# Relational layer's one-hot tiles moved from VectorE to ScalarE, link preparation run straight through, and the soft passes' iota row read from a PSUM copy

A Trainium2 kernel in raw Bass, reviewed for correctness before it was run.

## The reference

~~~python
import numpy as np
import jax
import jax.numpy as jnp
def _softmax(x, axis=-1):
    return jax.nn.softmax(x, axis=axis)
def _gelu(x):
    return jax.nn.gelu(x, approximate=True)
def _silu(x):
    return jax.nn.silu(x)
def _sigmoid(x):
    return jax.nn.sigmoid(x)
def _layernorm(x, axis=-1, eps=1e-05):
    m = jnp.mean(x, axis=axis, keepdims=True)
    v = jnp.var(x, axis=axis, keepdims=True)
    return (x - m) / jnp.sqrt(v + eps)
def _scatter_add(tgt, idx, src, axis=0):
    return tgt.at[idx].add(src)
def _segment_sum(src, seg, n):
    return jax.ops.segment_sum(src, seg, n)
kernel_name = 'mk_gnn_preln_d4_gnn_r32_447097'
def setup_inputs(seed: int=0):
    np.random.seed(seed)
    _w = jnp.asarray
    def _rec_inputs():
        import jax
        import jax.numpy as jnp
        _gk = jax.random.key(seed)
        x = -0.000202 + 1 * jax.random.normal(jax.random.fold_in(_gk, 1), (3125, 128), jnp.float32)
        src = jax.random.randint(jax.random.fold_in(_gk, 2), (100000,), 0, 3125, jnp.int32)
        dst = jnp.minimum((3125 * jax.random.uniform(jax.random.fold_in(_gk, 3), (100000,)) ** 2.0).astype(jnp.int32), 99999)
        _o = jnp.argsort(dst, stable=True)
        src = src[_o]
        dst = dst[_o]
        edge_attr_32 = 0.000196303 + 1.00016 * jax.random.normal(jax.random.fold_in(_gk, 12), (100000, 32), jnp.float32)
        edge_type_8 = jax.random.randint(jax.random.fold_in(_gk, 14), (100000,), 0, 8, jnp.int32)
        edge_weight = jax.random.uniform(jax.random.fold_in(_gk, 15), (100000,), jnp.float32, 0.0, 0.999999)
        return (x, src, dst, edge_attr_32, edge_type_8, edge_weight)
    x, src, dst, edge_attr_32, edge_type_8, edge_weight = _rec_inputs()
    def _L0_gnn_setup():
        import jax, jax.numpy as jnp
        import numpy as np
        N, F, H, E = (50000, 128, 128, 25000)
        BN_EPS = 1e-05
        key = jax.random.key(seed)
        k1, k2, k3, k4, k5, k6 = jax.random.split(key, 6)
        return {'feature': jax.random.normal(k1, (N, F), dtype=jnp.float32), 'weight': jax.random.normal(k2, (F, H), dtype=jnp.float32) * (1.0 / np.sqrt(H)), 'bias': jax.random.normal(k3, (H,), dtype=jnp.float32) * (1.0 / np.sqrt(H)), 'bn_gamma': jnp.ones((H,), dtype=jnp.float32), 'bn_beta': jnp.zeros((H,), dtype=jnp.float32), 'edge_weight': jax.random.uniform(k4, (E,), dtype=jnp.float32), 'edge_row': jax.random.randint(k5, (E,), 0, N, dtype=jnp.int32), 'edge_col': jax.random.randint(k6, (E,), 0, N, dtype=jnp.int32)}
    _L0_gnn_all = _L0_gnn_setup()
    _L0_gnn_in = {k: v for k, v in _L0_gnn_all.items() if k in ('weight', 'bias', 'bn_gamma', 'bn_beta')}
    del _L0_gnn_all
    def _L1_gnn_setup():
        import jax, jax.numpy as jnp
        import numpy as np
        N_NODES = 50000
        N_EDGES = 25000
        IN_FEAT = 128
        OUT_FEAT = 128
        NUM_REL = 8
        key = jax.random.key(seed)
        k_h, k_w, k_s, k_d, k_r = jax.random.split(key, 5)
        h = jax.random.normal(k_h, (N_NODES, IN_FEAT), dtype=jnp.float32)
        gain = float(np.sqrt(2.0))
        bound = gain * float(np.sqrt(6.0 / (IN_FEAT + OUT_FEAT)))
        weight = jax.random.uniform(k_w, (NUM_REL, IN_FEAT, OUT_FEAT), dtype=jnp.float32, minval=-bound, maxval=bound)
        src = jax.random.randint(k_s, (N_EDGES,), 0, N_NODES, dtype=jnp.int64)
        dst = jax.random.randint(k_d, (N_EDGES,), 0, N_NODES, dtype=jnp.int64)
        rel = jax.random.randint(k_r, (N_EDGES,), 0, NUM_REL, dtype=jnp.int64)
        return {'h': h, 'weight': weight, 'src': src, 'dst': dst, 'rel': rel}
    _L1_gnn_all = _L1_gnn_setup()
    _L1_gnn_in = {k: v for k, v in _L1_gnn_all.items() if k in ('weight',)}
    del _L1_gnn_all
    def _L2_gnn_setup():
        import jax, jax.numpy as jnp
        import numpy as np
        N_NODES = 50000
        N_EDGES = 18750
        CHANNELS = 128
        HEADS = 8
        key = jax.random.key(seed)
        k1, k2, k3 = jax.random.split(key, 3)
        x = jax.random.normal(k1, (N_NODES, CHANNELS), dtype=jnp.float32)
        edge_index = jax.random.randint(k2, (2, N_EDGES), 0, N_NODES, dtype=jnp.int32)
        att = jax.random.normal(k3, (HEADS, 2 * (CHANNELS // HEADS)), dtype=jnp.float32)
        return {'x': x, 'edge_index': edge_index, 'att': att}
    _L2_gnn_all = _L2_gnn_setup()
    _L2_gnn_in = {k: v for k, v in _L2_gnn_all.items() if k in ('att',)}
    del _L2_gnn_all
    def _L3_gnn_setup():
        import jax, jax.numpy as jnp
        import numpy as np
        N_NODES = 50000
        N_EDGES = 25000
        IN_F = 128
        OUT_F = 128
        HEADS = 8
        HEAD_DIM = OUT_F // HEADS
        EDGE_F = 32
        key = jax.random.key(seed)
        ks = jax.random.split(key, 14)
        s = lambda fan_in: 1.0 / np.sqrt(fan_in)
        return {'node_features': jax.random.normal(ks[0], (N_NODES, IN_F), jnp.float32), 'edge_index': jax.random.randint(ks[1], (2, N_EDGES), 0, N_NODES, jnp.int64), 'edge_features': jax.random.normal(ks[2], (N_EDGES, EDGE_F), jnp.float32), 'Wq': jax.random.uniform(ks[3], (IN_F, OUT_F), jnp.float32, -s(IN_F), s(IN_F)), 'bq': jnp.zeros((OUT_F,), jnp.float32), 'Wk': jax.random.uniform(ks[4], (IN_F, OUT_F), jnp.float32, -s(IN_F), s(IN_F)), 'bk': jnp.zeros((OUT_F,), jnp.float32), 'Wv': jax.random.uniform(ks[5], (IN_F, OUT_F), jnp.float32, -s(IN_F), s(IN_F)), 'bv': jnp.zeros((OUT_F,), jnp.float32), 'We': jax.random.uniform(ks[6], (EDGE_F, HEADS), jnp.float32, -s(EDGE_F), s(EDGE_F)), 'be': jnp.zeros((HEADS,), jnp.float32), 'Wo': jax.random.uniform(ks[7], (OUT_F, OUT_F), jnp.float32, -s(OUT_F), s(OUT_F)), 'bo': jnp.zeros((OUT_F,), jnp.float32)}
    _L3_gnn_all = _L3_gnn_setup()
    _L3_gnn_in = {k: v for k, v in _L3_gnn_all.items() if k in ('Wq', 'bq', 'Wk', 'bk', 'Wv', 'bv', 'We', 'be', 'Wo', 'bo')}
    del _L3_gnn_all
    return {'x': x, 'src': src, 'dst': dst, 'edge_attr_32': edge_attr_32, 'edge_type_8': edge_type_8, 'edge_weight': edge_weight, 'L0_gnn_weight': _L0_gnn_in['weight'], 'L0_gnn_bias': _L0_gnn_in['bias'], 'L0_gnn_bn_gamma': _L0_gnn_in['bn_gamma'], 'L0_gnn_bn_beta': _L0_gnn_in['bn_beta'], 'L1_gnn_weight': _L1_gnn_in['weight'], 'L2_gnn_att': _L2_gnn_in['att'], 'L3_gnn_Wq': _L3_gnn_in['Wq'], 'L3_gnn_bq': _L3_gnn_in['bq'], 'L3_gnn_Wk': _L3_gnn_in['Wk'], 'L3_gnn_bk': _L3_gnn_in['bk'], 'L3_gnn_Wv': _L3_gnn_in['Wv'], 'L3_gnn_bv': _L3_gnn_in['bv'], 'L3_gnn_We': _L3_gnn_in['We'], 'L3_gnn_be': _L3_gnn_in['be'], 'L3_gnn_Wo': _L3_gnn_in['Wo'], 'L3_gnn_bo': _L3_gnn_in['bo']}
def reference(x, src, dst, edge_attr_32, edge_type_8, edge_weight, L0_gnn_weight, L0_gnn_bias, L0_gnn_bn_gamma, L0_gnn_bn_beta, L1_gnn_weight, L2_gnn_att, L3_gnn_Wq, L3_gnn_bq, L3_gnn_Wk, L3_gnn_bk, L3_gnn_Wv, L3_gnn_bv, L3_gnn_We, L3_gnn_be, L3_gnn_Wo, L3_gnn_bo):
    import jax
    import jax.numpy as jnp
    def _L0_gnn_ref(feature, weight, bias, bn_gamma, bn_beta, edge_weight, edge_row, edge_col):
        import jax, jax.numpy as jnp
        import numpy as np
        N, F, H, E = (50000, 128, 128, 25000)
        BN_EPS = 1e-05
        xw = feature @ weight
        msgs = edge_weight[:, None] * xw[edge_col]
        agg = jax.ops.segment_sum(msgs, edge_row, num_segments=feature.shape[0])
        new_feature = agg + bias
        mean = jnp.mean(new_feature, axis=0)
        var = jnp.var(new_feature, axis=0)
        new_feature = (new_feature - mean) * jax.lax.rsqrt(var + BN_EPS) * bn_gamma + bn_beta
        new_feature = jax.nn.relu(new_feature)
        return feature + new_feature
    def _L1_gnn_ref(h, weight, src, dst, rel):
        import jax, jax.numpy as jnp
        import numpy as np
        N_NODES = 50000
        N_EDGES = 25000
        IN_FEAT = 128
        OUT_FEAT = 128
        NUM_REL = 8
        n_nodes = h.shape[0]
        hw = jnp.einsum('ni,rio->nro', h, weight)
        msg = hw[src, rel]
        out = jax.ops.segment_sum(msg, dst, num_segments=n_nodes)
        return out
    def _L2_gnn_ref(x, edge_index, att):
        import jax, jax.numpy as jnp
        import numpy as np
        N_NODES = 50000
        N_EDGES = 18750
        CHANNELS = 128
        HEADS = 8
        src, dst = (edge_index[0], edge_index[1])
        n = x.shape[0]
        h = att.shape[0]
        d = att.shape[1] // 2
        x_src = x[src].reshape(-1, h, d)
        x_dst = x[dst].reshape(-1, h, d)
        a_src, a_dst = (att[:, :d], att[:, d:])
        alpha = jnp.einsum('ehd,hd->eh', x_src, a_src) + jnp.einsum('ehd,hd->eh', x_dst, a_dst)
        alpha = jnp.where(alpha >= 0, alpha, 0.2 * alpha)
        seg_max = jax.ops.segment_max(alpha, dst, num_segments=n)
        seg_max = jnp.maximum(seg_max, 0.0)
        alpha = jnp.exp(alpha - seg_max[dst])
        seg_sum = jax.ops.segment_sum(alpha, dst, num_segments=n)
        alpha = alpha / jnp.maximum(seg_sum[dst], 1e-10)
        weighted = x_src * alpha[..., None]
        out = jax.ops.segment_sum(weighted, dst, num_segments=n)
        return out.reshape(n, -1)
    def _L3_gnn_ref(node_features, edge_index, edge_features, Wq, bq, Wk, bk, Wv, bv, We, be, Wo, bo):
        import jax, jax.numpy as jnp
        import numpy as np
        N_NODES = 50000
        N_EDGES = 25000
        IN_F = 128
        OUT_F = 128
        HEADS = 8
        HEAD_DIM = OUT_F // HEADS
        EDGE_F = 32
        n_nodes = node_features.shape[0]
        n_edges = edge_index.shape[1]
        sources, targets = (edge_index[0], edge_index[1])
        scale = HEAD_DIM ** (-0.5)
        Q = (node_features @ Wq + bq).reshape(n_nodes, HEADS, HEAD_DIM)
        K = (node_features @ Wk + bk).reshape(n_nodes, HEADS, HEAD_DIM)
        V = (node_features @ Wv + bv).reshape(n_nodes, HEADS, HEAD_DIM)
        Q_t = Q[targets]
        K_s = K[sources]
        V_s = V[sources]
        scores = jnp.sum(Q_t * K_s, axis=-1) * scale
        scores = scores + (edge_features @ We + be)
        max_s = jax.ops.segment_max(scores, targets, num_segments=n_nodes)
        scores = scores - max_s[targets]
        exp_s = jnp.exp(scores)
        denom = jax.ops.segment_sum(exp_s, targets, num_segments=n_nodes) + 1e-10
        probs = exp_s / denom[targets]
        weighted_V = probs[:, :, None] * V_s
        aggregated = jax.ops.segment_sum(weighted_V.reshape(n_edges, -1), targets, num_segments=n_nodes)
        return aggregated @ Wo + bo
    edge_index = jnp.stack([src, dst])
    h = jnp.maximum(_layernorm(x, axis=-1), 0.0)
    x = x + _L0_gnn_ref(h, L0_gnn_weight, L0_gnn_bias, L0_gnn_bn_gamma, L0_gnn_bn_beta, edge_weight, src, dst)
    h = jnp.maximum(_layernorm(x, axis=-1), 0.0)
    x = x + _L1_gnn_ref(h, L1_gnn_weight, src, dst, edge_type_8)
    h = jnp.maximum(_layernorm(x, axis=-1), 0.0)
    x = x + _L2_gnn_ref(h, edge_index, L2_gnn_att)
    h = jnp.maximum(_layernorm(x, axis=-1), 0.0)
    x = x + _L3_gnn_ref(h, edge_index, edge_attr_32, L3_gnn_Wq, L3_gnn_bq, L3_gnn_Wk, L3_gnn_bk, L3_gnn_Wv, L3_gnn_bv, L3_gnn_We, L3_gnn_be, L3_gnn_Wo, L3_gnn_bo)
    return x
_drawn_inputs = setup_inputs
def setup_inputs(seed=0):
    import zlib
    import numpy as np
    out = dict(_drawn_inputs(seed))
    spreads = {'L0_gnn_bn_gamma': (1.0, 0.2),
     'L0_gnn_bn_beta': (0.0, 0.1),
     'L3_gnn_bq': (0.0, 0.8),
     'L3_gnn_bk': (0.0, 0.8),
     'L3_gnn_bv': (0.0, 0.8),
     'L3_gnn_be': (0.0, 0.8),
     'L3_gnn_bo': (0.0, 0.8)}
    factors = {'edge_attr_32': 8.0,
     'L0_gnn_bias': 8.0,
     'L3_gnn_Wq': 8.0,
     'L3_gnn_Wk': 8.0,
     'L3_gnn_Wv': 3.835,
     'L3_gnn_We': 8.0,
     'L3_gnn_Wo': 3.94}
    for name, (base, spread) in spreads.items():
        noise = np.random.default_rng([zlib.crc32(name.encode()), seed]).standard_normal(out[name].shape)
        drawn = base * np.exp(spread * noise) if base else spread * noise
        out[name] = jnp.asarray(drawn.astype(out[name].dtype))
    for name, factor in factors.items():
        out[name] = (out[name] * factor).astype(out[name].dtype)
    return out
~~~

## The kernel before

This version passed the check below.

Parts that the change does not touch are left out, as marked.

~~~python
import concourse.bass as bass
from concourse import mybir
from contextlib import ExitStack
F32 = mybir.dt.float32
BF16 = mybir.dt.bfloat16
I32 = mybir.dt.int32
ALU = mybir.AluOpType
ACT = mybir.ActivationFunctionType
AXX = mybir.AxisListType.X
ENG = mybir.EngineType
P = 128
N = 3125
F = 128
E = 100000
EF = 32
NREL = 8
HEADS = 8
HD = F // HEADS
NB = -(-N // P)
NBX = NB + 1
NLAST = N - (NB - 1) * P
NLAST16 = 48
EP = 125
EP16 = 112
EC = E // EP
REC = 16
D_, S_, T_, W_, POS_, EE_ = 0, 1, 2, 3, 4, 8
NKEY = 64
PADKEY = NKEY * NKEY - 1
BODY = 16
QUAD = 4
HALF = 8
T = -(-(E // P + 1 + NB) // BODY) * BODY
BODIES = T // BODY
FL = P + 1
CE = BODIES * FL
BIG = 1e30
LN_EPS = 1e-5
ATT = 16
ATT_BUFS = 5
ATT_STEPS = 2 * ATT_BUFS
ATT_ROUNDS = EC // ATT // ATT_STEPS
GROUPS = P * EC // P
MG_T = E // P
TC = -(-T // P)
MSG = F + 1
PLACES = P * T
NQ = T // QUAD
NH = T // HALF
T_FULL = -(-(E // P + 1 + NB - 1) // HALF) * HALF
NQ_FULL = T_FULL // QUAD
NH_FULL = T_FULL // HALF
RING = 6
SPAN = RING * HALF
QUADS = SPAN // QUAD
DEEP = 4
HOTS = 8
TURNED = 5
TURN_AHEAD = 3
ENDS = 6
AHEAD = 3
ROUNDS = T // SPAN
CHUNKS = SPAN // BODY
SETS = -(-BODIES // QUAD)
N_BASES = BODIES * (QUAD + 1)
REL_BUFS = 7
SET_AT = 4
END_AT = SET_AT + 4 * SETS + 4
LATER = REL_BUFS + 1
N_FIRST = 1 + QUAD
N_CONSTS = 5 + 7 + 1 + 2 * HEADS
assert EP * EC == E and EC % (2 * ATT * ATT_BUFS) == 0 and NB % 2 == 1 and T * REC * 4 <= 56 * 1024
assert SPAN * 2 * F + QUAD * F + 2 * QUAD * HEADS <= T * REC and SPAN * (F + 1) + AHEAD * HALF + (TURNED + HOTS) * QUAD * F <= T * REC and ROUNDS * SPAN == T and RING % 2 == RING % AHEAD == 0
assert BODY * HEADS == P and CHUNKS == 3
def gnn(nc, a, out):
    ctx = ExitStack()
    with ctx:
        def sb(name, shape, dt=F32):
            return ctx.enter_context(nc.sbuf_tensor(name, shape, dt))
        def sem(name):
            return ctx.enter_context(nc.semaphore(name))
        def dram(name, shape, dt=F32):
            return nc.dram_tensor(name, shape, dt, kind="Internal").ap()
        rec = dram("rec", [P * EC, REC])
# ... lines 85 to 92 left out
        X = sb("X", [P, NB, F])
# ... lines 94 to 148 left out
        banks = ctx.enter_context(nc.psum_tensor("banks", [P, 8, QUAD * P], F32))
# ... lines 150 to 153 left out
        N_OH = AHEAD * HALF * P
# ... lines 155 to 159 left out
        H = work[:, 0:NB * F].rearrange("p (b f) -> p b f", f=F)
# ... lines 161 to 188 left out
        sc_ring = arena[:, spare + 3 * P:spare + 6 * P].rearrange("p (c w) -> p c w", c=CHUNKS)
        spare += 6 * P
        ends_sel = arena[:, spare:spare + 2 * BODY].rearrange("p (a t) -> p a t", a=2)
        ends_in = arena[0:HEADS, spare + 2 * BODY:spare + 4 * BODY].rearrange("p (a t) -> p a t", a=2)
        carry = arena[0:HEADS, spare + 4 * BODY:spare + 6 * BODY + 1]
        carry_col = arena[:, spare + 6 * BODY + 2:spare + 6 * BODY + 4]
        rescale = arena[0:HEADS, spare + 6 * BODY + 4:spare + 6 * BODY + 7]
        flat_attr = attr[:, :, :, :].rearrange("p a b c -> p (a b c)")
        oht_ring = flat_attr[:, 0:2 * QUAD * P].rearrange("p (r q c) -> p r q c", q=QUAD, c=P)
        carry_exp = flat_attr[0:HEADS, 2 * QUAD * P:2 * QUAD * P + 2 * P].rearrange("p (a k) -> p a k", a=2)
        links = [flat_attr[0:HEADS, 1280 + i * T // 2:1280 + (i + 1) * T // 2].bitcast(BF16) for i in range(3)]
        first_local = flat_attr[0:HEADS, 1280 + 3 * T // 2:1280 + 3 * T // 2 + BODIES]
        turn_bank = psA[:, 0:2, :].rearrange("p a b -> p (a b)")
        link_bank = psA[:, 2:4, :].rearrange("p a b -> p (a b)")
        quad_sums = psA[:, 4:8, 0:F + HEADS]
        quad_bases = maps[:, 0:N_BASES].rearrange("p (c v) -> p c v", v=QUAD + 1)
        scan_in = [onehot[:, 0, 4 * i:4 * i + 4, :] for i in range(2)]
        scan_id = [onehot[:, 1, 4 * i:4 * i + 4, :] for i in range(2)]
        ids_row = [onehot[0:HEADS, 2, :, :].rearrange("p a b -> p (a b)")[:, 0:T],
                   onehot[0:HEADS, 0, :, :].rearrange("p a b -> p (a b)")[:, 0:T]]
        same_row = [onehot[0:HEADS, 1, :, :].rearrange("p a b -> p (a b)")[:, 0:T],
                    flat_acc_0[0:HEADS, T:2 * T]]
        rel_oh = arena[:, N_OH:N_OH + REL_BUFS * QUAD * P].rearrange("p (q j c) -> p q j c", j=QUAD, c=P)
        spare_bank = banks[:, 7, :]
        stage0 = 2 * NB * F
        rel_stage = work[:, stage0:stage0 + 2 * NREL * F].rearrange("p (r w) -> p r w", r=2)
        kv_stage = rel_stage[:, :, 0:2 * F]
        dst_i = scores[:, 0:EC].bitcast(I32)
        src_i = scores[:, EC:2 * EC].bitcast(I32)
        typ_i = scores[:, 2 * EC:3 * EC].bitcast(I32)
        w_in = scores[:, 3 * EC:4 * EC]
# ... lines 220 to 241 left out
        place_t2 = idx_a[:, 0:T]
        def bc(ap, n):
            return ap.rearrange("p (k o) -> p k o", o=1).to_broadcast([ap.shape[0], ap.shape[1], n])
        def rep(ap, n):
            return ap.rearrange("p (o k) -> p o k", o=1).to_broadcast([ap.shape[0], n, ap.shape[1]])
        def blocks_of(engine, row, first, n, top=NB):
            _, regs = nc.values_load_multi_w_load_instructions(
                maps[row:row + 1, bass.ds(first, n)], engines=[engine], min_val=0, max_val=top,
# ... lines 250 to 311 left out
        tile_ends = sem("tile_ends")
        ends_copied = sem("ends_copied")
        tile_ends_rdy = sem("tile_ends_rdy")
        sc_turned = sem("sc_turned")
        ends_rdy = sem("ends_rdy")
        ends_mm = sem("ends_mm")
        carry_rdy = sem("carry_rdy")
        carry_mm = sem("carry_mm")
        diff_rdy = sem("diff_rdy")
        diff_turned = sem("diff_turned")
        rescale_exp = sem("rescale_exp")
        rescale_rdy = sem("rescale_rdy")
        rescale_turned = sem("rescale_turned")
        scaled = sem("scaled")
        src_sub = sem("src_sub")
        centred = sem("centred")
        squared = sem("squared")
        ln_var = sem("ln_var")
        ln_sd = sem("ln_sd")
        h_rdy = sem("h_rdy")
        h_t = sem("h_t")
        h_t_sb = sem("h_t_sb")
        h_mm = sem("h_mm")
        h_out = sem("h_out")
        h_out_act = sem("h_out_act")
        tab_out = [sem(f"tab_out{i}") for i in range(2)]
        msgs_done = sem("msgs_done")
        bn_in = sem("bn_in")
        bn_mm = sem("bn_mm")
        bn_var = sem("bn_var")
        bn_sd = sem("bn_sd")
# ... lines 343 to 394 left out
        def _(sp):
# ... lines 396 to 434 left out
            for h in range(RING, NH_FULL):
                sp.wait_ge(agg, at_agg["0b"] + (h - RING + 1) * HALF)
                load_half(h * HALF, h % RING)
            for b in range(NB):
                sp.wait_ge(h_out, NB + b + 1)
                sp.wait_ge(h_out_act, b + 1)
                sp.dma_start(rel_table.rearrange("(n r) f -> n (r f)", r=NREL)[b * P:(b + 1) * P, :],
                             rel_stage[:, b % 2, :]).then_inc(tab_out[b % 2], 16)
            sp.wait_ge(h_rdy, 3)
            sp.dma_start(gat_table.rearrange("(b p) w -> p b w", p=P)[:, :, 0:F], H).then_inc(tab_out[0], 16)
            sp.wait_ge(h_out, 3 * NB)
            sp.dma_start(gat_table.rearrange("(b p) w -> p b w", p=P)[:, :, F:F + HEADS],
                         H2[:, :, 0:HEADS]).then_inc(tab_out[1], 16)
# ... lines 448 to 456 left out
        def _(pool):
# ... lines 458 to 541 left out
            for n, table, ring in ((2, gat_table, gat_ring), (3, kv_table, kv_ring)):
# ... lines 543 to 549 left out
                for q in range(NQ_FULL):
                    if q >= QUADS:
                        pool.wait_ge(agg, at_agg[f"{n}"] + QUAD * (q + 1) - SPAN)
                    for t in range(QUAD * q, QUAD * (q + 1)):
                        nc.gpsimd.indirect_dma_start(
                            ring[:, t % SPAN, :], None, table,
                            bass.IndirectOffsetOnAxis(ap=idx_a[:, t:t + 1], axis=0)).then_inc(quad_in[q % QUADS], 16)
        @block.scalar
        def _(act):
            act.dma_start(X[:, 0:NB - 1, :], a["x"][0:(NB - 1) * P, :].rearrange("(b p) f -> p b f", p=P))\
                .then_inc(x_in, 16)
            act.wait_ge(pads_set, 2)
            for rows in (slice(0, NLAST16), slice(NLAST16, NLAST)):
                act.dma_start(X[rows, NB - 1, :], a["x"][(NB - 1) * P:N, :][rows, :]).then_inc(x_in, 16)
            act.dma_start(w0[:], a["L0_gnn_weight"]).then_inc(first_in, 16)
            for i in range(QUAD):
                act.dma_start(we_blk[EF * i:EF * (i + 1), HEADS * i:HEADS * (i + 1)], a["L3_gnn_We"])\
                    .then_inc(first_in, 16)
            def load(dst, src):
                act.dma_start(dst, src).then_inc(consts_in, 16)
            def load_consts():
                load(w_rel[:], a["L1_gnn_weight"].rearrange("r i o -> i r o"))
# ... lines 572 to 578 left out
                for h in range(HEADS):
                    for i in range(2):
                        load(att_col[HD * h:HD * (h + 1), i:i + 1],
                             a["L2_gnn_att"][h, HD * i:HD * (i + 1)].rearrange("(n o) -> n o", o=1))
            def squares(at):
                for i in range(2):
                    act.wait_ge(centred, at + i + 1)
                    nc.scalar.activation(H2[:, nodes_part(i), :], H[:, nodes_part(i), :], ACT.Square)\
                        .then_inc(squared, 1)
            def std(n):
                squares(squares_at[n])
                act.wait_ge(ln_var, n)
                nc.scalar.activation(col[:, 4, :], col[:, 3, :], ACT.Sqrt).then_inc(ln_sd, 1)
            def transpose_out(n, b):
                act.wait_ge(h_t, n * NB + b + 1)
                nc.scalar.activation(hT[:, b % 2, :], psT[:, b % 2, 0, :], ACT.Copy).then_inc(h_t_sb, 1)
            def soft_out(n, ex):
                ph = f"{n}"
                def turn_out(q):
                    act.wait_ge(tr_done, at_turn[ph] + q + 1)
                    nc.scalar.activation(oht_ring[:, q % 2, :, :], psT[:, q % 2, :, :], ACT.Copy).then_inc(oht_rdy, 1)
                def body(i, k, q, linking):
                    done = at_chunk[ph] + i
                    if linking and k == 3:
                        act.wait_ge(diff_turned, done)
                        nc.scalar.activation(ex((i - 1) % CHUNKS),
                                             link_bank[:, 64:64 + P].rearrange("p (t h) -> p t h", h=HEADS),
                                             ACT.Exp, scale=-1.0).then_inc(ex_rdy, 1)
                    if q + 2 < NQ_FULL:
                        turn_out(q + 2)
                    if linking and k == 2:
                        act.wait_ge(diff_rdy, done)
                        nc.scalar.activation(rescale[:, 1:2], rescale[:, 0:1], ACT.Exp, scale=-1.0)\
                            .then_inc(rescale_exp, 1)
# ... lines 613 to 618 left out
            for b in range(NB):
                if b + 1 < NB:
                    transpose_out(0, b + 1)
                act.wait_ge(h_mm, b + 1)
                nc.scalar.activation(nodes[:, b, :], pout(b)[:, 0:F], ACT.Copy).then_inc(h_out, 1)
            act.wait_ge(work_zero, 1)
            def attr_out(g, i):
                act.wait_ge(attr_t, g * ATT_STEPS + (i + 1))
                if not isinstance(g, int) or i >= 2:
                    act.wait_ge(attr_mm, g * ATT_STEPS + (i - 1))
                nc.scalar.activation(onehot_t[:, i % 2, :, 0:EP], psT[:, i % 2, :, 0:EP], ACT.Copy)\
                    .then_inc(attr_t_sb, 1)
            def biases_out(g, i):
                act.wait_ge(attr_mm, g * ATT_STEPS + (i + 1))
                nc.scalar.activation(recs[0:EP, bass.ds(g * (ATT_STEPS * ATT) + i * ATT, ATT), EE_:EE_ + HEADS],
                                     psG[0:EP, i % 2, 0, :].rearrange("p (c h) -> p c h", h=HEADS), ACT.Copy)\
# ... lines 635 to 640 left out
            for q in range(NQ_FULL):
                act.wait_ge(tr_done, q + 1)
                if q >= TURNED:
                    act.wait_ge(got, q - TURNED + 1)
                nc.scalar.activation(onehot_tq[:, q % TURNED, :, :], ps_turn[q % DEEP], ACT.Copy).then_inc(oht_rdy, 1)
            squares(squares_at["bn"])
            act.wait_ge(bn_var, 1)
            nc.scalar.activation(bn[:, 2, :], bn[:, 1, :], ACT.Sqrt).then_inc(bn_sd, 1)
            std(2)
            transpose_out(1, 0)
            for b in range(NB):
                if b + 1 < NB:
                    transpose_out(1, b + 1)
                act.wait_ge(h_mm, NB + b + 1)
                if b >= 2:
                    act.wait_ge(tab_out[b % 2], 16 * (b // 2))
                nc.scalar.activation(rel_stage[:, b % 2, 0:512], pout(b)[:, 0:512], ACT.Copy)\
                    .then_inc(h_out_act, 1)
            for m in range(SETS):
                act.wait_ge(ids_turned, m + 1)
                nc.scalar.activation(scan_id[m % 2], spare_bank.rearrange("p (j c) -> p j c", c=P), ACT.Copy).then_inc(ids_copied, 1)
            std(3)
            for b in range(NB):
                transpose_out(2, b)
            soft_out(2, lambda c: gat_ring[:, BODY * c:BODY * (c + 1), F:F + HEADS])
            std(4)
            for b in range(NB):
                transpose_out(3, b)
            soft_out(3, lambda c: kv_ring[:, BODY * c:BODY * (c + 1), F - HEADS:F])
            for b in range(NB):
                transpose_out(4, b)
        @block.tensor
        def _(pe):
            def node_products(n, weights):
                pe.wait_ge(h_rdy, n + 1)
                nc.tensor.transpose(psT[:, 0, 0, :], H[:, 0, :], ident).then_inc(h_t, 1)
                for b in range(NB):
                    if b + 1 < NB:
                        nc.tensor.transpose(psT[:, (b + 1) % 2, 0, :], H[:, b + 1, :], ident).then_inc(h_t, 1)
                    pe.wait_ge(h_t_sb, n * NB + b + 1)
                    if b >= 2:
                        pe.wait_ge(h_out, n * NB + b - 1)
                        if n == 1:
                            pe.wait_ge(h_out_act, b - 1)
# ... lines 685 to 690 left out
            def soft_pass(n, rows, width, sum_rows):
                ph = f"{n}"
                def turn(q):
                    pe.wait_ge(oh_rdy, at_oh[ph] + q + 1)
                    for j in range(QUAD):
                        ins = nc.tensor.transpose(psT[:, q % 2, j, :], span_oh[:, q % QUADS, j, :], ident)
# ... lines 697 to 709 left out
                def sum_quad(q, places):
                    pe.wait_ge(added, at_added[ph] + QUAD * q)
                    zero_sums(True)
                    pe.wait_ge(wgt_rdy, NQ_FULL * (n - 2) + q + 1)
                    for j in range(QUAD):
                        nc.tensor.matmul(quad_sums[:, bass.ds(places[j], 1), :], span_oh[:, q % QUADS, j, :],
                                         sum_rows(QUAD * (q % QUADS) + j), start=False, stop=False)
                    zero_sums(False).then_inc(agg, QUAD)
                held = {"blocks": blocks_of(ENG.PE, 0, 0, BODY)}
                def body(i, k, q, linking):
                    done = at_chunk[ph] + i
                    if linking and k == 0:
                        pe.wait_ge(quad_rdy, at_quad[ph] + min(q, NQ_FULL))
                        pe.wait_ge(diff_rdy, done - 1)
                        nc.tensor.transpose(turn_bank[:, 0:P], sc_ring[:, (i - 1) % CHUNKS, :], ident).then_inc(sc_turned, 1)
                    if q + 2 < NQ_FULL:
                        turn(q + 2)
# ... lines 727 to 747 left out
                    if linking and k == 2:
                        pe.wait_ge(diff_rdy, done)
                        nc.tensor.transpose(link_bank[:, 64:64 + P], seg_a, ident).then_inc(diff_turned, 1)
                    if linking and k == 3:
                        pe.wait_ge(rescale_rdy, done)
# ... lines 753 to 823 left out
            for i in range(4 * TC):
# ... lines 825 to 832 left out
                ins.then_inc(group_t, 1)
            pe.wait_ge(h_out, NB)
            def turn(q):
                pe.wait_ge(oh_rdy, q + 1)
                if q >= DEEP:
                    pe.wait_ge(oht_rdy, q - DEEP + 1)
# ... lines 839 to 843 left out
            for q in range(NQ_FULL):
# ... lines 845 to 854 left out
                ins.then_inc(got, 1)
            pe.wait_ge(quad_rdy, NQ_FULL)
            zero_blocks(True)
            for h in range(NH_FULL):
                if h % 2 == 0:
                    blocks = blocks_of(ENG.PE, 32, HALF * h, BODY)
                pe.wait_ge(oh_rdy, at_oh["0b"] + h + 1)
                pe.wait_ge(msg_in[h % RING], 16 * (h // RING + 1))
                for j in range(HALF):
                    ins = nc.tensor.matmul(block_sums[:, bass.ds(blocks[HALF * (h % 2) + j], 1), :],
                                           onehot[:, h % AHEAD, j, :], msg_seq[:, h % RING, j, 0:F],
                                           start=False, stop=False)
                ins.then_inc(agg, HALF)
            zero_blocks(False).then_inc(sums_done, 1)
            for i, src in enumerate((H, H2)):
                if i == 0:
                    pe.wait_ge(bn_in, 1)
                for b in range(NB):
                    if i == 1 and b in (0, nodes_part(1).start):
                        pe.wait_ge(squared, squares_at["bn"] + (1 if b == 0 else 2))
                    k = NLAST if b == NB - 1 else P
                    ins = nc.tensor.matmul(psG[:, 0, 0, :], ones[0:k, :], src[0:k, b, :],
# ... lines 877 to 886 left out
            def spread_ends(i):
                row, half = (0, 0, P - 1, P - 1, 0)[i], slice((i % 2) * (T // 2), (i % 2 + 1) * (T // 2))
                pe.wait_ge(ids_copied, SETS)
                pe.wait_ge(ends_copied, i)
                what = dst_id[:, half] if i < 4 else dst_local[:, 0:T:BODY]
                nc.tensor.matmul(spare_bank[0:HEADS, 0:what.shape[1]], ident[:, row:row + 1].to_broadcast([P, HEADS]), what,
                                 start=True, stop=True).then_inc(tile_ends, 1)
            pe.wait_ge(h_out, 2 * NB)
            pe.wait_ge(h_out_act, NB)
            zero_blocks(True)
            for q in range(NQ_FULL):
                if q % QUAD == 0:
# ... lines 899 to 901 left out
                    if 0 <= q - END_AT < 20:
                        spread_ends((q - END_AT) // 4)
                pe.wait_ge(oh_rdy, at_oh["1"] + q + 1)
                pe.wait_ge(quad_in[q % QUADS], 16 * QUAD * (q // QUADS + 1))
                for j in range(QUAD):
                    ins = nc.tensor.matmul(block_sums[:, bass.ds(blocks[QUAD * (q % QUAD) + j], 1), :],
                                           rel_oh[:, q % REL_BUFS, j, :], row_ring[:, (QUAD * q + j) % SPAN, :],
                                           start=False, stop=False)
                ins.then_inc(agg, QUAD)
            zero_blocks(False).then_inc(sums_done, 1)
            node_products(2, [att_blk[:]])
# ... lines 913 to 917 left out
        def _(dve):
            V = nc.vector
            def drain():
                dve.drain()
            def layernorm(n):
# ... lines 923 to 929 left out
                        .then_inc(centred, 1)
                for i in range(2):
                    dve.wait_ge(squared, squares_at[n] + i + 1)
                    V.tensor_reduce(col[:, 2, nodes_part(i)], H2[:, nodes_part(i), :], AXX, ALU.add)
                drain()
                V.tensor_scalar(col[:, 3, :], col[:, 2, :], 1.0 / F, LN_EPS, ALU.mult, ALU.add).then_inc(ln_var, 1)
                dve.wait_ge(ln_sd, n)
                V.reciprocal(col[:, 5, :], col[:, 4, :])
                drain()
                V.scalar_tensor_tensor(H, H, 0.0, bc(col[:, 5, :], F), ALU.max, ALU.mult).then_inc(h_rdy, 1)
            def block_out(n, b, put):
                dve.wait_ge(h_mm, n * NB + b + 1)
                put(b, pout(b)).then_inc(h_out, 1)
            def soft_pass(n, f0, weights, score):
                ph, d0 = f"{n}", (F if f0 == 0 else 0)
                def hot(q):
                    V.tensor_tensor(span_oh[:, q % QUADS, :, :], rep(iota[:, :], QUAD),
                                    bc(dst_local[:, QUAD * q:QUAD * q + QUAD], P), ALU.is_equal).then_inc(oh_rdy, 1)
                def segments(ch):
                    dve.wait_ge(sc_turned, ch + (at_chunk[ph] + 1))
                    starts = flags[:, ch * FL:(ch + 1) * FL]
                    V.tensor_tensor_scan(seg_a, starts[:, 0:P], turn_bank[:, 0:P], -BIG, ALU.add, ALU.max)
                    drain()
                    V.tensor_tensor_scan(seg_b[:, ::-1], starts[:, 1:FL][:, ::-1], seg_a[:, ::-1], -BIG, ALU.add, ALU.max)
                    drain()
                    V.tensor_tensor(ends_sel, rep(tile_sel[:], 2), bc(seg_b[:, ::P - 1], BODY), ALU.mult)\
                        .then_inc(ends_rdy, 1)
                def carries(ch):
                    dve.wait_ge(ends_mm, ch + (at_chunk[ph] + 1))
                    lk, through, back = (row[:, ch * BODY:(ch + 1) * BODY] for row in links)
                    V.tensor_tensor(ends_in[:, 1, :], link_bank[0:HEADS, BODY:2 * BODY], lk, ALU.add)
                    V.tensor_tensor(ends_in[:, 0, 0:BODY - 1], link_bank[0:HEADS, 1:BODY], lk[:, 0:BODY - 1], ALU.add)
# ... lines 962 to 999 left out
                def scale_first(ch, block):
                    dve.wait_ge(rescale_turned, ch + (at_chunk[ph] + 1))
                    dve.wait_ge(added, ch * BODY + at_added[ph])
                    by = link_bank[:, 192:192 + HEADS]
                    rows = acc[:, bass.ds(block, 1), f0:f0 + F].rearrange("p o (h d) -> p (o h) d", d=HD)
                    V.tensor_tensor(rows, rows, bc(by, HD), ALU.mult).then_inc(scaled, 1)
                    den = acc[:, bass.ds(block, 1), d0:d0 + HEADS]
                    V.tensor_tensor(den, den, by.rearrange("p (o h) -> p o h", o=1), ALU.mult).then_inc(scaled, 1)
                def add_quad(q, base):
                    dve.wait_ge(agg, q * QUAD + (at_agg[ph] + QUAD))
                    dve.wait_ge(added, q * QUAD + at_added[ph])
                    at = acc[:, bass.ds(base, QUAD), :]
                    V.tensor_tensor(at, at, quad_sums, ALU.add).then_inc(added, QUAD)
                held = {}
                def body(i, k, q, linking):
                    if q + 3 < NQ_FULL:
                        if q + 3 >= QUADS:
                            dve.wait_ge(agg, at_agg[ph] + QUAD * (q + 4 - QUADS))
                        hot(q + 3)
                    if 0 <= q - 9 < NQ_FULL:
                        if k == 1:
                            held["bases"] = blocks_of(ENG.DVE, 96, (i - 2) * (QUAD + 1), QUAD, NBX - QUAD)
                            if i > 2:
                                dve.wait_ge(scaled, at_scaled[ph] + 2 * (i - 2))
                        add_quad(q - 9, held["bases"][(k - 1) % 4])
                    if k == 0 and i > 2:
                        scale_first(i - 2, blocks_of(ENG.DVE, 96, (i - 3) * (QUAD + 1) + QUAD, 1)[0])
                    if 0 <= q - 8 < NQ_FULL:
                        dve.wait_ge(ex_rdy, at_chunk[ph] + i - 1)
                        rows, ex = weights(QUAD * ((q - 8) % QUADS))
                        rows = rows.rearrange("p s (h d) -> p s h d", d=HD)
                        V.tensor_tensor(rows, rows, ex.rearrange("p s (h o) -> p s h o", o=1)
                                        .to_broadcast([P, QUAD, HEADS, HD]), ALU.mult).then_inc(wgt_rdy, 1)
                    if q < NQ_FULL:
                        dve.wait_ge(got, at_got[ph] + q + 1)
                        dve.wait_ge(quad_in[q % QUADS], 16 * QUAD * (at_in[ph] * quad_turns[q % QUADS] + q // QUADS + 1))
                        score(q, sc_ring[:, i % CHUNKS, QUAD * HEADS * k:QUAD * HEADS * (k + 1)])
                    if linking:
                        pieces[k](i - 1)
                V.memset(carry[:, :], -BIG)
                drain()
                for q in range(3):
                    hot(q)
                steps(body)
                dve.wait_ge(added, at_added[ph] + T_FULL)
            def shares(eps_op, f0):
                den, d0 = H2[:, :, 0:HEADS], (F if f0 == 0 else 0)
                V.tensor_scalar(den, acc[:, 0:NB, d0:d0 + HEADS], 1e-10, None, eps_op)
                drain()
                V.reciprocal(den, den)
                drain()
                V.tensor_tensor(H.rearrange("p b (h d) -> p b h d", d=HD),
                                acc[:, 0:NB, f0:f0 + F].rearrange("p b (h d) -> p b h d", d=HD),
                                den.rearrange("p b (h o) -> p b h o", o=1).to_broadcast([P, NB, HEADS, HD]), ALU.mult)\
                    .then_inc(acc_used, 1)
            V.memset(dst_i, PADKEY)
            V.memset(src_i, PADKEY).then_inc(pads_set, 1)
            V.memset(X[:, NB - 1, :], 0.0)
# ... lines 1058 to 1285 left out
            def hot_deep(q):
                if q >= HOTS:
                    dve.wait_ge(tr_done, q - HOTS + 1)
                V.tensor_tensor(onehot_q[:, q % HOTS, :, :], rep(iota[:, :], QUAD),
                                bc(dst_local[:, QUAD * q:QUAD * q + QUAD], P), ALU.is_equal).then_inc(oh_rdy, 1)
            for q in range(HOTS - 1):
                hot_deep(q)
            for q in range(NQ_FULL):
# ... lines 1294 to 1297 left out
                if q >= QUADS:
                    dve.wait_ge(quad_out[q % QUADS], 16 * QUAD * (q // QUADS))
                V.tensor_tensor(msg_ring[:, k:k + QUAD, 0:F], ps_got[q % DEEP],
                                bc(weight[:, QUAD * q:QUAD * q + QUAD], F), ALU.mult)
# ... lines 1302 to 1305 left out
            def prepare(h):
# ... lines 1307 to 1311 left out
                dve.wait_ge(src_sub, h + 1)
                V.tensor_tensor(onehot[:, b, :, :], rep(iota[:, :], HALF), bc(local, P), ALU.is_equal).then_inc(oh_rdy, 1)
            dve.wait_ge(oh_rdy, at_oh["0b"])
            prepare(0)
            prepare(1)
            prepare(2)
            for h in range(AHEAD, NH_FULL):
                dve.wait_ge(agg, at_agg["0b"] + HALF * (h - AHEAD + 1))
                prepare(h)
            dve.wait_ge(sums_done, 1)
            V.tensor_tensor(H, block_sums[:, 0:NB, :], rep(vecs[:, 0, :], NB), ALU.add).then_inc(bn_in, 1)
            dve.wait_ge(bn_mm, 1)
            V.tensor_scalar(bn[:, 0, :], psG[:, 0, 0, :], 1.0 / N, None, ALU.mult)
# ... lines 1325 to 1349 left out
            def widen(m):
                k = min(QUAD, BODIES - QUAD * m)
                V.tensor_copy(scan_in[m % 2][:, 0:k, :].rearrange("p a (t h) -> p (a t) h", h=HEADS),
                              bc(dst_id[:, QUAD * BODY * m:BODY * (QUAD * m + k)], HEADS)).then_inc(ids_wide, 1)
            def compare_ids(m):
                k = min(QUAD, BODIES - QUAD * m)
                dve.wait_ge(ids_copied, m + 1)
                V.tensor_tensor(fl_c[:, QUAD * m:QUAD * m + k, 1:P], scan_id[m % 2][:, 0:k, 1:P],
                                scan_id[m % 2][:, 0:k, 0:P - 1], ALU.not_equal)
                if m + 2 < SETS:
                    widen(m + 2)
            def set_links():
                drain()
                firsts, lasts = ids_row
                linked, whole = same_row
                V.tensor_tensor(whole, firsts, lasts, ALU.is_equal)
                V.tensor_tensor(linked[:, 0:T - 1], lasts[:, 0:T - 1], firsts[:, 1:T], ALU.is_equal)
                V.memset(linked[:, T - 1:T], 0.0)
                drain()
                V.tensor_tensor(firsts, linked, whole, ALU.mult)
                V.tensor_tensor(lasts[:, 0:T - 1], linked[:, 0:T - 1], whole[:, 1:T], ALU.mult)
                V.memset(lasts[:, T - 1:T], 0.0)
                drain()
                for row, to in ((linked, links[0]), (firsts, links[1]), (lasts, links[2])):
                    V.tensor_scalar(to, row, -1.0, BIG, ALU.add, ALU.mult)
                drain()
                V.memset(vio[:, 0:1], 0.0).then_inc(links_set, 1)
            fl_c = flags[:, 0:CE].rearrange("p (j e) -> p j e", e=FL)
            widen(0)
            widen(1)
            for q in range(NQ_FULL):
                at = q - LATER
                if 0 <= at - SET_AT < 4 * SETS and q % 4 == 0:
                    compare_ids((at - SET_AT) // 4)
                if at == END_AT - 3:
                    V.memset(fl_c[:, :, 0:1], 0.0)
                    V.memset(fl_c[:, :, P:FL], 0.0)
                    V.tensor_reduce(tile_sel[:], ident.rearrange("p (t h) -> p t h", h=HEADS), AXX, ALU.add)
                    V.tensor_reduce(head_sel[:], ident.rearrange("p (t h) -> p h t", h=HEADS), AXX, ALU.add)
                    drain()
                    V.tensor_scalar(flags[:, 0:CE], flags[:, 0:CE], -BIG, None, ALU.mult)
                if 0 <= at - END_AT < 20 and q % 4 == 0:
                    i = (at - END_AT) // 4
                    to = ids_row[i // 2][:, (i % 2) * (T // 2):(i % 2 + 1) * (T // 2)] if i < 4 else first_local
                    dve.wait_ge(tile_ends, i + 1)
                    V.tensor_copy(to, spare_bank[0:HEADS, 0:to.shape[1]]).then_inc(ends_copied, 1)
                if at == END_AT + 20:
                    set_links()
                if at == END_AT + 24:
                    V.tensor_tensor(sc_t, sc_t, rep(be[:], T), ALU.add)
                if q >= REL_BUFS:
                    dve.wait_ge(agg, at_agg["1"] + QUAD * (q - REL_BUFS + 1))
                V.tensor_tensor(rel_oh[:, q % REL_BUFS, :, :], rep(iota[:, :], QUAD),
                                bc(dst_local[:, QUAD * q:QUAD * q + QUAD], P), ALU.is_equal).then_inc(oh_rdy, 1)
            dve.wait_ge(sums_done, 2)
            V.tensor_tensor(X[:, :, :], X[:, :, :], block_sums[:, 0:NB, :], ALU.add)
            drain()
            layernorm(3)
            def gat_out(b, ps):
                V.tensor_copy(H2[:, b, 0:HEADS], ps[:, 0:HEADS])
                return V.tensor_copy(s_dst[:, b, :], ps[:, HEADS:2 * HEADS])
            for b in range(NB):
                block_out(2, b, gat_out)
            def gat_score(q, to):
                r = q % QUADS
                raw = raws[:, q % 2, :].rearrange("p (s h) -> p s h", h=HEADS)
                V.tensor_tensor(raw, psG[:, q % 2, :, 0:HEADS], gat_ring[:, QUAD * r:QUAD * r + QUAD, F:F + HEADS], ALU.add)\
                    .then_inc(sum_rdy, 1)
                dve.wait_ge(sum_rdy, q + 1)
# ... lines 1419 to 1432 left out
            for b in range(NB):
                block_out(3, b, kv_out)
            def kv_score(q, to):
                r, raw = q % QUADS, raws[:, q % 2, :]
                V.tensor_tensor(prod.rearrange("p (s w) -> p s w", w=F), psG[:, q % 2, :, :],
                                kv_ring[:, QUAD * r:QUAD * r + QUAD, 0:F], ALU.mult).then_inc(prod_rdy, 1)
                dve.wait_ge(prod_rdy, q + 1)
                V.tensor_reduce(raw, prod.rearrange("p (s d) -> p s d", d=HD), AXX, ALU.add).then_inc(sum_rdy, 1)
                dve.wait_ge(sum_rdy, NQ_FULL + q + 1)
                V.scalar_tensor_tensor(to, raw, float(HD) ** -0.5, scores[:, QUAD * HEADS * q:QUAD * HEADS * (q + 1)],
                                       ALU.mult, ALU.add).then_inc(quad_rdy, 1)
            soft_pass(3, HEADS, lambda s: (kv_ring[:, s:s + QUAD, F:2 * F], kv_ring[:, s:s + QUAD, F - HEADS:F]), kv_score)
            shares(ALU.add, HEADS)
            drain()
            V.tensor_tensor(X[:, :, :], X[:, :, :], rep(vecs[:, 6, :], NB), ALU.add).then_inc(h_rdy, 1)
            for b in range(NB):
                block_out(4, b, lambda b, ps: V.tensor_tensor(X[:, b, :], X[:, b, :], ps[:, 0:F], ALU.add))
_INS = ["x", "src", "dst", "edge_attr_32", "edge_type_8", "edge_weight", "L0_gnn_weight", "L0_gnn_bias",
        "L0_gnn_bn_gamma", "L0_gnn_bn_beta", "L1_gnn_weight", "L2_gnn_att", "L3_gnn_Wq", "L3_gnn_bq",
        "L3_gnn_Wk", "L3_gnn_bk", "L3_gnn_Wv", "L3_gnn_bv", "L3_gnn_We", "L3_gnn_be", "L3_gnn_Wo", "L3_gnn_bo"]
def kernel(**inputs):
# ... lines 1454 to 1458 left out
    for name in _INS:
        arr = np.ascontiguousarray(inputs[name])
        arrays[f"in_{name}"] = arr
        args[name] = nc.dram_tensor(f"in_{name}", arr.shape, mybir.dt.from_np(arr.dtype), kind="ExternalInput").ap()
    out = nc.dram_tensor("out_x", (N, F), F32, kind="ExternalOutput").ap()
# ... lines 1464 to 1467 left out
~~~

## The change

The relational layer's one-hot tiles are now built on ScalarE as relu(1 − |dst_local − iota|), in a seven-slot ring one quad ahead of its use. The ids copies are interleaved into that loop, and VectorE works through its flag and link preparation without pacing itself by quads. In the two softmax layers the one-hot comparison takes the iota row from a copy in an unused part of PSUM bank 0, so it has only one SBUF tensor input. The SBUF row is kept for the one step per body in which TensorE writes that bank.

~~~diff
--- before.py
+++ after.py
@@ -65,9 +65,8 @@
 N_BASES = BODIES * (QUAD + 1)
 REL_BUFS = 7
 SET_AT = 4
 END_AT = SET_AT + 4 * SETS + 4
-LATER = REL_BUFS + 1
 N_FIRST = 1 + QUAD
 N_CONSTS = 5 + 7 + 1 + 2 * HEADS
 assert EP * EC == E and EC % (2 * ATT * ATT_BUFS) == 0 and NB % 2 == 1 and T * REC * 4 <= 56 * 1024
 assert SPAN * 2 * F + QUAD * F + 2 * QUAD * HEADS <= T * REC and SPAN * (F + 1) + AHEAD * HALF + (TURNED + HOTS) * QUAD * F <= T * REC and ROUNDS * SPAN == T and RING % 2 == RING % AHEAD == 0
@@ -200,8 +199,9 @@
         first_local = flat_attr[0:HEADS, 1280 + 3 * T // 2:1280 + 3 * T // 2 + BODIES]
         turn_bank = psA[:, 0:2, :].rearrange("p a b -> p (a b)")
         link_bank = psA[:, 2:4, :].rearrange("p a b -> p (a b)")
         quad_sums = psA[:, 4:8, 0:F + HEADS]
+        iota_bank = banks[:, 0, P:2 * P]
         quad_bases = maps[:, 0:N_BASES].rearrange("p (c v) -> p c v", v=QUAD + 1)
         scan_in = [onehot[:, 0, 4 * i:4 * i + 4, :] for i in range(2)]
         scan_id = [onehot[:, 1, 4 * i:4 * i + 4, :] for i in range(2)]
         ids_row = [onehot[0:HEADS, 2, :, :].rearrange("p a b -> p (a b)")[:, 0:T],
@@ -323,8 +323,9 @@
         rescale_rdy = sem("rescale_rdy")
         rescale_turned = sem("rescale_turned")
         scaled = sem("scaled")
         src_sub = sem("src_sub")
+        apart_rdy = sem("apart_rdy")
         centred = sem("centred")
         squared = sem("squared")
         ln_var = sem("ln_var")
         ln_sd = sem("ln_sd")
@@ -655,11 +656,30 @@
                 if b >= 2:
                     act.wait_ge(tab_out[b % 2], 16 * (b // 2))
                 nc.scalar.activation(rel_stage[:, b % 2, 0:512], pout(b)[:, 0:512], ACT.Copy)\
                     .then_inc(h_out_act, 1)
-            for m in range(SETS):
+            def apart(q):
+                if q >= REL_BUFS:
+                    act.wait_ge(agg, at_agg["1"] + QUAD * (q - REL_BUFS + 1))
+                for t in range(QUAD * q, QUAD * q + QUAD):
+                    ins = nc.scalar.activation(rel_oh[:, q % REL_BUFS, t % QUAD, :], iota[:, :], ACT.Abs,
+                                               bias=dst_local[:, t:t + 1], scale=-1.0)
+                ins.then_inc(apart_rdy, 1)
+            def together(q):
+                act.wait_ge(apart_rdy, q + 1)
+                nc.scalar.activation(rel_oh[:, q % REL_BUFS, :, :], rel_oh[:, q % REL_BUFS, :, :], ACT.Relu,
+                                     bias=ones[:, 0:1], scale=-1.0).then_inc(oh_rdy, 1)
+            def copy_ids(m):
                 act.wait_ge(ids_turned, m + 1)
                 nc.scalar.activation(scan_id[m % 2], spare_bank.rearrange("p (j c) -> p j c", c=P), ACT.Copy).then_inc(ids_copied, 1)
+            apart(0)
+            for q in range(NQ_FULL):
+                if q + 1 < NQ_FULL:
+                    apart(q + 1)
+                together(q)
+                at = q - SET_AT - QUAD
+                if 0 <= at < QUAD * SETS and at % QUAD == 0:
+                    copy_ids(at // QUAD)
             std(3)
             for b in range(NB):
                 transpose_out(2, b)
             soft_out(2, lambda c: gat_ring[:, BODY * c:BODY * (c + 1), F:F + HEADS])
@@ -941,10 +961,10 @@
                 dve.wait_ge(h_mm, n * NB + b + 1)
                 put(b, pout(b)).then_inc(h_out, 1)
             def soft_pass(n, f0, weights, score):
                 ph, d0 = f"{n}", (F if f0 == 0 else 0)
-                def hot(q):
-                    V.tensor_tensor(span_oh[:, q % QUADS, :, :], rep(iota[:, :], QUAD),
+                def hot(q, row):
+                    V.tensor_tensor(span_oh[:, q % QUADS, :, :], rep(row, QUAD),
                                     bc(dst_local[:, QUAD * q:QUAD * q + QUAD], P), ALU.is_equal).then_inc(oh_rdy, 1)
                 def segments(ch):
                     dve.wait_ge(sc_turned, ch + (at_chunk[ph] + 1))
                     starts = flags[:, ch * FL:(ch + 1) * FL]
@@ -1014,9 +1034,9 @@
                 def body(i, k, q, linking):
                     if q + 3 < NQ_FULL:
                         if q + 3 >= QUADS:
                             dve.wait_ge(agg, at_agg[ph] + QUAD * (q + 4 - QUADS))
-                        hot(q + 3)
+                        hot(q + 3, iota[:, :] if k == 0 and i else iota_bank)
                     if 0 <= q - 9 < NQ_FULL:
                         if k == 1:
                             held["bases"] = blocks_of(ENG.DVE, 96, (i - 2) * (QUAD + 1), QUAD, NBX - QUAD)
                             if i > 2:
@@ -1036,11 +1056,13 @@
                         score(q, sc_ring[:, i % CHUNKS, QUAD * HEADS * k:QUAD * HEADS * (k + 1)])
                     if linking:
                         pieces[k](i - 1)
                 V.memset(carry[:, :], -BIG)
+                dve.wait_ge(h_out, (n + 1) * NB)
+                V.tensor_copy(iota_bank, iota[:, :])
                 drain()
                 for q in range(3):
-                    hot(q)
+                    hot(q, iota_bank)
                 steps(body)
                 dve.wait_ge(added, at_added[ph] + T_FULL)
             def shares(eps_op, f0):
                 den, d0 = H2[:, :, 0:HEADS], (F if f0 == 0 else 0)
@@ -1376,32 +1398,22 @@
                 V.memset(vio[:, 0:1], 0.0).then_inc(links_set, 1)
             fl_c = flags[:, 0:CE].rearrange("p (j e) -> p j e", e=FL)
             widen(0)
             widen(1)
-            for q in range(NQ_FULL):
-                at = q - LATER
-                if 0 <= at - SET_AT < 4 * SETS and q % 4 == 0:
-                    compare_ids((at - SET_AT) // 4)
-                if at == END_AT - 3:
-                    V.memset(fl_c[:, :, 0:1], 0.0)
-                    V.memset(fl_c[:, :, P:FL], 0.0)
-                    V.tensor_reduce(tile_sel[:], ident.rearrange("p (t h) -> p t h", h=HEADS), AXX, ALU.add)
-                    V.tensor_reduce(head_sel[:], ident.rearrange("p (t h) -> p h t", h=HEADS), AXX, ALU.add)
-                    drain()
-                    V.tensor_scalar(flags[:, 0:CE], flags[:, 0:CE], -BIG, None, ALU.mult)
-                if 0 <= at - END_AT < 20 and q % 4 == 0:
-                    i = (at - END_AT) // 4
-                    to = ids_row[i // 2][:, (i % 2) * (T // 2):(i % 2 + 1) * (T // 2)] if i < 4 else first_local
-                    dve.wait_ge(tile_ends, i + 1)
-                    V.tensor_copy(to, spare_bank[0:HEADS, 0:to.shape[1]]).then_inc(ends_copied, 1)
-                if at == END_AT + 20:
-                    set_links()
-                if at == END_AT + 24:
-                    V.tensor_tensor(sc_t, sc_t, rep(be[:], T), ALU.add)
-                if q >= REL_BUFS:
-                    dve.wait_ge(agg, at_agg["1"] + QUAD * (q - REL_BUFS + 1))
-                V.tensor_tensor(rel_oh[:, q % REL_BUFS, :, :], rep(iota[:, :], QUAD),
-                                bc(dst_local[:, QUAD * q:QUAD * q + QUAD], P), ALU.is_equal).then_inc(oh_rdy, 1)
+            for m in range(SETS):
+                compare_ids(m)
+            V.memset(fl_c[:, :, 0:1], 0.0)
+            V.memset(fl_c[:, :, P:FL], 0.0)
+            V.tensor_reduce(tile_sel[:], ident.rearrange("p (t h) -> p t h", h=HEADS), AXX, ALU.add)
+            V.tensor_reduce(head_sel[:], ident.rearrange("p (t h) -> p h t", h=HEADS), AXX, ALU.add)
+            drain()
+            V.tensor_scalar(flags[:, 0:CE], flags[:, 0:CE], -BIG, None, ALU.mult)
+            for i in range(5):
+                to = ids_row[i // 2][:, (i % 2) * (T // 2):(i % 2 + 1) * (T // 2)] if i < 4 else first_local
+                dve.wait_ge(tile_ends, i + 1)
+                V.tensor_copy(to, spare_bank[0:HEADS, 0:to.shape[1]]).then_inc(ends_copied, 1)
+            set_links()
+            V.tensor_tensor(sc_t, sc_t, rep(be[:], T), ALU.add)
             dve.wait_ge(sums_done, 2)
             V.tensor_tensor(X[:, :, :], X[:, :, :], block_sums[:, 0:NB, :], ALU.add)
             drain()
             layernorm(3)
~~~

## The check

The check is the build for the chip, then a run in the instruction-level simulator with its race detector on. The run must end, and the outputs must be finite and agree with the reference within bounds. The ways it can end:

A. it passes
B. a data race: two accesses to the same memory (SBUF, PSUM or DRAM) that nothing orders, a PSUM bank conflict among them
C. a semaphore race: a wait that different increments can meet, or an increment or clear that is not ordered with a wait and can change what the wait sees
D. deadlock or hang: instructions wait on each other for ever, whether the build finds the cycle, the simulator stops, or the run times out
E. NaN or inf turns up in an output or on the way
F. wrong values: finite, but they differ from the reference by more than the check allows
G. a read of memory that was never written or still holds another tile's data, or an access out of bounds
H. the build refuses the kernel: no space, an operand or instruction that the hardware rules do not allow, or a check of the builder such as low-precision accumulation
I. the chip stops the program with an error

## The review, before the run

Sizes: NQ_FULL = 202, REL_BUFS = 7, SETS = 13, SET_AT = 4, END_AT = 60, BODIES = 51.

**rel_oh ring.** ScalarE is now the only writer and TensorE the only other engine that reads.
- Reuse: `apart(q)` waits `agg >= at_agg["1"] + QUAD * (q - REL_BUFS + 1)`, so quad q−7's matmuls are done.
- Same-engine read after write: `together(q)` waits `apart_rdy >= q + 1`. The increment sits on the last of four in-order activations.
- Look-ahead: at trip q, `apart(q+1)` needs quad q−6 consumed. Of this ring, that quad needs only a one-hot already issued, so there is no cycle in the ring itself.
- First writes: ScalarE has passed `h_mm` up to 2·NB, hence `h_rdy` 2. Earlier users of this arena range precede that in the code shown. The ids buffers lie in `onehot`, below N_OH = 3072, where `rel_oh` starts.

**oh_rdy with a new incrementer.** VectorE's 0b increments were all waited on by TensorE before `h_mm` let ScalarE start. VectorE's next increments follow `sums_done` 2. The totals stay at 202, so the `at_oh` offsets hold.

**ids chain.**
- TensorE turns set m at q = 4+4m, before that quad's `oh_rdy` wait. ScalarE runs `copy_ids(m)` at q = 8+4m, after needing only quad 2+4m from `agg`.
- Turning set m needs copy m−1, which ScalarE makes at its trip 4+4m. The last copy is at q = 56, and `spread_ends(0)` at q = 60 waits for all 13.
- `scan_id[m % 2]`: `widen(m)` follows the read in `compare_ids(m-2)`, and TensorE's turn needs that widen. The copy cannot overtake the read.
- `spread_ends(i)` waits `ends_copied` i and VectorE waits `tile_ends` i+1, so they alternate.
- `set_links` starts with a drain. It reuses `scan_in` and `scan_id` storage after their last readers.
- Link work now follows TensorE's q = 76 instead of quad 80. Every ring has already turned by then, so no first-use ordering is lost.

**One-hot numerics.** `dst_local` goes through an fp32 matmul with `ident`, so it is fp32 and legal as a bias. For integers, relu(1 − |d − i|) is exactly 1 or 0, and large padding values give 0. A fractional or NaN padding value would behave differently from `is_equal`. Nothing shown produces one.

**iota_bank: the place that deserves least trust.** It lies in bank 0, which appears to be `turn_bank`'s bank. The Trainium skill's PSUM page says two engines on one bank and quadrant collide even at disjoint columns.
- TensorE's transpose into `turn_bank[:, 0:P]` at (i, k=0) waits `quad_rdy` for q, so VectorE's score(q−1) and the hot of step (i−1, 3) are complete.
- VectorE's hot at (i, 0) uses SBUF `iota`. Its next PSUM read is at (i, 1), after `segments` waited on `sc_turned` at (i, 0).
- The tail is safe: hots stop at q = 198, and later transposes have no competing read.
- Other hidden TensorE writes to bank 0 would break this. The visible linking results go to `link_bank`, and sums to `quad_sums`.
- A transpose's first_mm clears bits and not data (same page), so the copy survives.
- Setup: VectorE has waited `h_mm` and then `h_out >= (n+1)*NB`, so the product banks have been written and read. A drain separates the copy from the first hot. The copy is remade for n = 3, after `node_products(3)` overwrites it.

**Build.** By the Trainium skill's ScalarE page, Abs, Relu and Copy are filler functions present in every table set. A PSUM fp32 broadcast input with one SBUF input is legal on VectorE. One semaphore is added and no memory. `LATER` has no remaining visible use.

Chances: A 77%, B 9%, C 2%, D 3%, E 1%, F 4%, G 1%, H 3%, I 0%.

Forecast: A

## The result

The version passed the check. It also gave the right result on a Trainium2 chip.

## An earlier try

An earlier version of this change failed with a data race:

~~~text
RaceCondition: Single-core race (core 0)
WRITE(banks) without proper synchronization with prior op READ(banks) which is DVE instruction #3333, but this WRITE is only synchronized with DVE instructions through #3329.
Prior Instruction I-89127 : DVE TensorTensor out=[dt.float32@work_set+6400:[[13056, 128], [1, 256]]] in=[dt.float32@banks_set+128:[[4096, 128], [1, 256]], dt.float32@vecs_set+512:[[896, 128], [1, 256]]] op=AluOpType.add  update:S[h_out]++1
Current Instruction I-89129 : DVE TensorCopy out=[dt.float32@banks_set+128:[[4096, 128], [1, 128]]] in=[dt.float32@iota_set:[[128, 128], [1, 128]]] 
~~~

From that version to this one:

~~~diff
--- before.py
+++ after.py
@@ -1051,18 +1051,19 @@
                         V.tensor_tensor(rows, rows, ex.rearrange("p s (h o) -> p s h o", o=1)
                                         .to_broadcast([P, QUAD, HEADS, HD]), ALU.mult).then_inc(wgt_rdy, 1)
                     if q < NQ_FULL:
                         dve.wait_ge(got, at_got[ph] + q + 1)
                         dve.wait_ge(quad_in[q % QUADS], 16 * QUAD * (at_in[ph] * quad_turns[q % QUADS] + q // QUADS + 1))
                         score(q, sc_ring[:, i % CHUNKS, QUAD * HEADS * k:QUAD * HEADS * (k + 1)])
                     if linking:
                         pieces[k](i - 1)
                 V.memset(carry[:, :], -BIG)
+                dve.wait_ge(h_out, (n + 1) * NB)
                 V.tensor_copy(iota_bank, iota[:, :])
                 drain()
                 for q in range(3):
                     hot(q, iota_bank)
                 steps(body)
                 dve.wait_ge(added, at_added[ph] + T_FULL)
             def shares(eps_op, f0):
                 den, d0 = H2[:, :, 0:HEADS], (F if f0 == 0 else 0)
                 V.tensor_scalar(den, acc[:, 0:NB, d0:d0 + HEADS], 1e-10, None, eps_op)
~~~

## Which parts matter

Each of these was run through the same check:

- the change without its part at lines 69 to 69 (from `LATER = REL_BUFS + 1`) of the kernel before: passed the check
- the change without its part at lines 327 to 662 (from `centred = sem("centred")`) of the kernel before: deadlocked ("DeadlockException: Deadlock detected! / simulate(): machine quiescent with 29 timeline(s) still parked — deadlock: /   core 0 I-12369: parked on SemWait { wait: SyncWait { sync_type: semaphore, id: 196, ant_name: Some("ids_turned"), wait_mode: sem_ge_imm, wait_value: Some(1), wait_reg: None }, receive_overhead_ns: 8 }")

## Why

**The copy into `iota_bank`.** This place is settled by a run. The earlier try lacked only `dve.wait_ge(h_out, (n + 1) * NB)` and failed with a data race on `banks`.

- The prior access was a VectorE read that started at `banks_set+128` and ran for 256 columns, 128 to 383. The copy writes columns 128 to 255.
- Its output address, `work_set+6400`, equals `stage0` = 2·25·128. That is slot 0 of the staging pair, so an even `b`. The last block, `b` = 24, fits, and the read carries the `h_out` increment. This makes it a `block_out(3, b, kv_out)` read.
- Reader and writer are both VectorE. In the earlier try, program order alone did not count: the copy was "only synchronized with DVE instructions through #3329", while the read was #3333. The `drain()` stood after the copy, so it could not help.
- With the line, VectorE waits for `h_out` to reach 75 at n = 2 and 100 at n = 3, which includes the last read's own increment. Moving the drain above the copy instead is not run.

**Bank 0 inside the soft passes.** The hot of step (i, 0), i > 0, reads SBUF `iota`. In that step TensorE transposes into `turn_bank[:, 0:P]`.
- Before the transpose, TensorE waits `quad_rdy` up to q, which follows the score of (i−1, 3) and therefore that step's hot.
- Afterwards `segments` waits `sc_turned`, and the next hot may read PSUM again.
- Dropping the condition `k == 0 and i` would let VectorE read the bank while TensorE writes it. That is not run. That `turn_bank` lies in bank 0 is inferred from this condition, because the definition of `psA` is left out.

**The `rel_oh` ring.**
- `apart(q)` waits for quad q−7's matmuls through `agg`.
- `together(q)` waits `apart_rdy` q+1 before it rewrites the slot in place.
- TensorE waits `oh_rdy` before its matmuls.

Without the `apart_rdy` wait, the second activation would read the first four's output with nothing but program order. As in the race above, two accesses on one engine would be ordered by program order alone, here a read after a write. It is not run.

**The ids copies among the one-hots.** The run without the ScalarE part deadlocked.
- The message does not name the engine, but in the code shown `ids_turned` is waited on by ScalarE. In code order, after its `rel_stage` copies, it stands in the old `for m in range(SETS)` loop on `ids_turned` 1.
- TensorE is the holder. In its relational loop it stands at q = 0 on `oh_rdy` for the first one-hot, before it reaches the turn that would raise `ids_turned`.
- VectorE's one-hot loop is gone, and in that run ScalarE builds none, so nothing raises `oh_rdy` for this layer. VectorE's `compare_ids(0)` waits for `ids_copied` in turn.

The message shown names one wait out of 29 parked timelines. The other two are read from the code, and the turn's exact trip is in left-out lines.

In the passing version the copy for set m comes at ScalarE's trip 8+4m, after earlier one-hots have been issued. Putting all copies before the one-hots would stop at the same `ids_turned` wait. That is not run.

**Numerics.** For integer rows, relu(1 − |d − i|) is exactly 1 or 0. The check and the chip run agree with the reference.

**`LATER`.** The run that kept the constant passed too. It has no visible use left.

**Not settled.** The earlier report names only the read before the n = 3 copy. Before the n = 2 copy, the printed `gat_out` reads only columns 0 to 15 of each product. Whether the change saves time is not shown.

## On a chip

The version gave the right result on a Trainium2 chip, so for that run the values, including the Abs and Relu one-hots, are not in doubt. By the Trainium skill's PSUM page, two engines on one bank and quadrant at the same time can return wrong data on silicon even at disjoint columns. The alternation around `iota_bank` therefore rests on the waits in the code, and one good run does not prove every timing.

## The review in hindsight

The forecast was right, and the review put its least trust in the right object. The deciding step was "VectorE has waited `h_mm` and then `h_out >= (n+1)*NB`, so the product banks have been written and read." That is exactly the line whose absence made the earlier try race.

The step was short, though. It did not say that the reads at stake were VectorE's own, so that program order on one engine would not have been enough. It took as given that the node products overwrite `iota_bank`. The placement of `pout` is left out above, so it could not check that; the earlier report confirms it for one block.

The pass-time argument, with `quad_rdy` before the transpose and `sc_turned` after it, used mostly visible lines (the list `pieces` is left out) and agrees with the clean run. The deadlocked run does not test the review's ordering of `copy_ids(m)` among the one-hots, because it takes away every one-hot of that layer and not just their place.

## What to carry to other kernels

When a change places new data in a PSUM region that an earlier phase used, look for a wait that covers the last reader of that region, even when that reader is on the same engine. Check that the wait or drain stands before the new write and not after it. When the production of a tile moves to another engine, check that the new producer issues enough tiles before it waits for something that the consumer does later in its loop. By the Trainium skill's PSUM page, check PSUM sharing by bank and quadrant, not by column.
